# A change to a kernel

A Trainium2 kernel in Tile for eight cores. Each change is traced through the code before it is run; then its result is given, and at the end why.

## The inputs

From the reference program:

~~~python
kernel_name = 'mk_macaron_d1_jaxref_r8_89667c'
~~~

The reference program's inputs, by name, type and shape, before any split over the cores:

~~~text
L0_attn_hidden_states: bfloat16 [2, 2048, 256]
L0_attn_residual: bfloat16 [2, 256, 256]
L0_attn_W_in: bfloat16 [256, 1344]
L0_attn_conv_w: bfloat16 [768, 4]
L0_attn_conv_b: bfloat16 [768]
L0_attn_A_log: bfloat16 [64]
L0_attn_D: bfloat16 [64]
L0_attn_dt_bias: bfloat16 [64]
L0_attn_norm_w: bfloat16 [512]
L0_attn_W_out: bfloat16 [512, 256]
L0_attn_mup_vector: bfloat16 [1344]
L0_ffn_w1: bfloat16 [704, 256]
L0_ffn_w2: bfloat16 [704, 256]
L0_ffn_w3: bfloat16 [256, 704]
~~~

## The kernel

This version passes the check below.

~~~python
import numpy as np
import ml_dtypes
import concourse.tile as tile
import concourse.bass as bass
from concourse import mybir
ACT = mybir.ActivationFunctionType
OP = mybir.AluOpType
BF = mybir.dt.bfloat16
F32 = mybir.dt.float32
AX = mybir.AxisListType
NT = 4
HT = [128] * 5 + [64]
LN_EPS = 1e-5
def input_shard_spec():
    return {}
def _consts():
    r = np.arange(128)
    R, M = r[:, None], r[None, :]
    blkR, blkM = R // 32, M // 32
    cols = []
    ident = (R == M)
    cols += [ident, -1.0 * ident]
    cols.append(M == (R % 8) * 16 + R // 8)
    for i in (1, 2, 3):
        cols.append((R > M) & (R < 32 * i))
    cols.append(R > M)
    cols.append((blkR == blkM) & (R <= M))
    cols.append(R <= M)
    cols.append(np.ones((128, 128)))
    cols.append(blkR < blkM)
    cols.append((R % 32) <= np.arange(32)[None, :])
    for t in range(32):
        cols.append((blkR == blkM) & (R > M) & (R % 32 <= t))
    return np.concatenate([np.asarray(c, np.float32) for c in cols], axis=1).astype(ml_dtypes.bfloat16)
def kernel(tc, ins, outs):
    nc = tc.nc
    g = {k.replace("L0_attn_", "").replace("L0_ffn_", ""): v for k, v in ins.items()}
    out = outs[0]
    cn = _consts()
    NCC = cn.shape[1]
    cdram = nc.inline_tensor(cn, name="kconst")
    msk = np.zeros((8, 4), np.float32)
    for c in range(8):
        for i in (1, 2, 3):
            msk[c, i - 1] = 1.0 if (c % 4) >= i else 0.0
    zdram = nc.inline_tensor(np.zeros((1, 8192), ml_dtypes.bfloat16), name="kzero")
    mdram = nc.inline_tensor(msk, name="kmask")
    x_flat = g["hidden_states"][:, :, :].rearrange("b t d -> (b t) d")
    from contextlib import ExitStack
    es = ExitStack()
    with es:
        sb = es.enter_context(tc.sbuf_pool(name="sb", bufs=1))
        wk = es.enter_context(tc.sbuf_pool(name="wk", bufs=2))
        pff = es.enter_context(tc.psum_pool(name="pff", bufs=3))
        ptp = es.enter_context(tc.psum_pool(name="ptp", bufs=2))
        pmm = es.enter_context(tc.psum_pool(name="pmm", bufs=3))
        def FF(shape):
            return pff.tile(shape, F32, name="ff")
        def TP(shape):
            return ptp.tile(shape, F32, name="tp")
        def MM(shape):
            return pmm.tile(shape, F32, name="mm")
        nc.scalar.preload_act_table_set("silu_and_others")
        pid = nc.gpsimd.partition_id()
        warm = sb.tile([128, 512], BF, name="warm")
        nc.vector.memset(warm[:], 0.0)
        pwarm = FF([128, 512])
        for i in range(15):
            nc.tensor.matmul(pwarm[:], warm[:, 0:128], warm[:], start=True, stop=True)
        w1 = sb.tile([128, 6, 256], BF, name="w1")
        w2 = sb.tile([128, 6, 256], BF, name="w2")
        w3 = sb.tile([128, 2, 704], BF, name="w3")
        for w in (w1, w2):
            nc.gpsimd.memset(w[64:128, 5, :], 0.0)
        xt = sb.tile([128, NT, 256], BF, name="xt")
        xh = sb.tile([3, 256], BF, name="xh")
        cst = sb.tile([128, NCC], BF, name="cst")
        NC0 = 1440
        dma = nc.sync.dma_start
        dma(out=w1[:, 0:5, :], in_=g["w1"][0:640, :].rearrange("(i p) d -> p i d", p=128))
        dma(out=w1[0:64, 5, :], in_=g["w1"][640:704, :])
        nc.scalar.dma_start(out=w2[:, 0:5, :], in_=g["w2"][0:640, :].rearrange("(i p) d -> p i d", p=128))
        nc.scalar.dma_start(out=w2[0:64, 5, :], in_=g["w2"][640:704, :])
        dma(out=cst[:, 0:384], in_=cdram[:, 0:384])
        nc.gpsimd.dma_start(out=xt[:], in_=x_flat[bass.ds(pid * 512, 512), :].rearrange("(j p) d -> p j d", p=128))
        dma(out=w3[:], in_=g["w3"][:, :].rearrange("(k p) h -> p k h", p=128))
        nc.gpsimd.dma_start(out=xh[:], in_=x_flat[bass.ds((pid * 512 + 4093) % 4096, 3), :])
        m4 = sb.tile([128, 4], F32, name="m4")
        nc.gpsimd.dma_start(out=m4[:], in_=mdram[bass.ds(pid, 1), :].to_broadcast([128, 4]))
        wi = sb.tile([128, 2, 1344], BF, name="wi")
        cb = sb.tile([128, 46], BF, name="cb")
        dma(out=cb[:, 10:34], in_=g["conv_w"][:, :].rearrange("(i p) k -> p i k", p=128))
        dma(out=wi[:], in_=g["W_in"][:, :].rearrange("(k p) c -> p k c", p=128))
        dma(out=cb[:, 0:10], in_=g["mup_vector"][0:1280].rearrange("(i p) -> p i", p=128))
        dma(out=cb[:, 34:36], in_=g["conv_b"][512:768].rearrange("(i p) -> p i", p=128))
        dma(out=cb[:, 36:40], in_=g["norm_w"][:].rearrange("(i p) -> p i", p=128))
        dma(out=cb[0:64, 40:41], in_=g["mup_vector"][1280:1344].unsqueeze(1))
        dma(out=cb[0:64, 41:42], in_=g["dt_bias"][:].unsqueeze(1))
        dma(out=cb[0:64, 42:43], in_=g["A_log"][:].unsqueeze(1))
        rows = sb.tile([1, 512], BF, name="rows")
        dma(out=rows[:], in_=g["conv_b"][0:512].unsqueeze(0))
        dma(out=cst[:, 384:NC0], in_=cdram[:, 384:NC0])
        dvec = sb.tile([128, 64], BF, name="dvec")
        dma(out=dvec[:], in_=g["D"][:].unsqueeze(0).to_broadcast([128, 64]))
        wo = sb.tile([128, 4, 256], BF, name="wo")
        wosrc = g["W_out"][:, :].rearrange("(h4 hg q) d -> q hg h4 d", h4=4, q=8)
        for q in range(8):
            dma(out=wo[16 * q:16 * q + 16, :, :], in_=wosrc[q])
        dma(out=cst[:, NC0:], in_=cdram[:, NC0:])
        def C(i, n=1):
            return cst[:, 128 * i:128 * (i + n)]
        ident, nident, PM = C(0), C(1), C(2)
        MX, ME, MB, MT, ONES, MOFF = [C(3), C(4), C(5)], C(6), C(7), C(8), C(9), C(10)
        TRI = cst[:, 1408:1440]
        MD = [cst[:, 1440 + 128 * t:1568 + 128 * t] for t in range(32)]
        ones32 = sb.tile([128, 128], F32, name="ones32")
        nc.vector.memset(ones32[:], 1.0)
        accs = sb.tile([128, 5], F32, name="accs")
        nc.vector.memset(accs[:], 0.0)
        mhalf = sb.tile([128, 4], F32, name="mhalf")
        nc.vector.memset(mhalf[:], -0.5)
        def keep_busy(rhs, n):
            pk = MM([128, 512])
            for _ in range(n):
                nc.tensor.matmul(pk[:, 0:rhs.shape[-1]], ident, rhs, start=True, stop=True)
        def lnorm(src, n, dst):
            st = wk.tile([128, 6], F32, name="lnst", bufs=5)
            mv = wk.tile([128, 2], F32, name="lnmv", bufs=5)
            rs = wk.tile([128, 1], F32, name="lnrs", bufs=5)
            nc.vector.bn_stats(st[0:n, :], src)
            nc.vector.bn_aggr(mv[0:n, :], st[0:n, :])
            nc.vector.tensor_scalar(rs[0:n, :], mv[0:n, 1:2], LN_EPS, None, OP.add)
            with tc.high_priority():
                nc.gpsimd.tensor_tensor(rs[0:n, :], rs[0:n, :], mhalf[0:n, 0:1], OP.pow)
            nc.vector.tensor_scalar(dst, src, mv[0:n, 0:1], rs[0:n, :], OP.subtract, OP.mult)
        def c4(ap):
            return ap.rearrange("p (h4 q hg) -> p h4 q hg", h4=4, q=8)
        def n4(ap):
            return ap.rearrange("p (h4 hg q) -> p h4 q hg", h4=4, q=8)
        def lnT(j, src, dstT, off, P):
            xn = wk.tile([128, 256], BF, name="xn", bufs=4)
            lnorm(src, 128, xn[:])
            pt = P([128, 2, 128])
            for k in range(2):
                nc.tensor.matmul(pt[:, k, :], xn[:, 128 * k:128 * k + 128], ident, start=True, stop=True)
            nc.scalar.copy(dstT[:, :, off + 128 * j:off + 128 * j + 128], pt[:])
        thr = sb.tile([128, 3, 2], F32, name="thr")
        qq = sb.tile([128, 6, 1536], BF, name="qq", tag="big")
        qa = [qq[:, i, :] for i in range(3)]
        qb = [qq[:, 3 + i, :] for i in range(3)]
        w1f = w1[:].rearrange("p a b -> p (a b)")
        w2f = w2[:].rearrange("p a b -> p (a b)")
        w3f = w3[:].rearrange("p a b -> p (a b)")
        def thresholds(i, acc):
            gp = MM([128, 1])
            for n, a in enumerate(acc):
                nc.tensor.matmul(gp[:], ones32[:], accs[:, a:a + 1], start=(n == 0), stop=(n == len(acc) - 1))
            sc = 0.5 / (704.0 * 256.0)
            nc.vector.tensor_scalar(thr[:, i, 0:1], gp[:], sc, 0.5e-8, OP.mult, OP.add)
            nc.vector.tensor_scalar(thr[:, i, 1:2], gp[:], -sc, -0.5e-8, OP.mult, OP.add)
        def quant(i, flat, n):
            a, b = qa[i], qb[i]
            nc.vector.tensor_scalar(a[:, 0:n], flat, thr[:, i, 0:1], None, OP.is_gt)
            nc.vector.tensor_scalar(b[:, 0:n], flat, thr[:, i, 1:2], None, OP.is_lt)
            return a, b
        w1T = sb.tile([128, 2, 704], BF, name="w1T")
        w2T = sb.tile([128, 2, 704], BF, name="w2T")
        w3T = sb.tile([128, 6, 256], BF, name="w3T")
        xnT = sb.tile([128, 2, 515], BF, name="xnT")
        def t12(a, b, dst):
            a3 = a.rearrange("p (i d) -> p i d", d=256)
            b3 = b.rearrange("p (i d) -> p i d", d=256)
            for k in range(2):
                pts = [FF([128, 512]), FF([128, 512])]
                for i in range(6):
                    o = pts[i // 4][:, 128 * (i % 4):128 * (i % 4) + HT[i]]
                    n = HT[i]
                    nc.tensor.matmul(o, a3[0:n, i, 128 * k:128 * k + 128], ident[0:n, 0:n], start=True, stop=False)
                    nc.tensor.matmul(o, b3[0:n, i, 128 * k:128 * k + 128], nident[0:n, 0:n], start=False, stop=True)
                nc.scalar.copy(dst[:, k, 0:512], pts[0][:])
                nc.scalar.copy(dst[:, k, 512:704], pts[1][:, 0:192])
        st0 = sb.tile([128, NT, 6], F32, name="st0")
        mv0 = sb.tile([128, NT, 2], F32, name="mv0")
        rs0 = sb.tile([128, NT], F32, name="rs0")
        junk = wk.tile([128, 1536], BF, name="junk", bufs=1)
        def xn1(j):
            xn = wk.tile([128, 256], BF, name="xn", bufs=4)
            nc.vector.tensor_scalar(xn[:], xt[:, j, :], mv0[:, j, 0:1], rs0[:, j:j + 1], OP.subtract, OP.mult)
            pt = TP([128, 2, 128])
            for k in range(2):
                nc.tensor.matmul(pt[:, k, :], xn[:, 128 * k:128 * k + 128], ident, start=True, stop=True)
            nc.scalar.copy(xnT[:, :, 3 + 128 * j:131 + 128 * j], pt[:])
        with tc.manual_schedule(engines={mybir.EngineType.DVE, mybir.EngineType.Activation, mybir.EngineType.Pool}):
            nc.scalar.activation(junk[:, 0:768], w1f[:, 0:768], ACT.Abs, accum_out=accs[:, 0:1])
            nc.vector.tensor_reduce(accs[:, 1:2], w1f[:, 768:1536], AX.X, OP.add, apply_absolute_value=True)
            nc.scalar.activation(junk[:, 0:768], w2f[:, 0:768], ACT.Abs, accum_out=accs[:, 2:3])
            nc.vector.tensor_reduce(accs[:, 3:4], w2f[:, 768:1536], AX.X, OP.add, apply_absolute_value=True)
            nc.scalar.activation(junk[:, 0:1408], w3f, ACT.Abs, accum_out=accs[:, 4:5])
            thresholds(0, [0, 1])
            keep_busy(xt[:, 0, :], 10)
            a, b = quant(0, w1f, 1536)
            t12(a, b, w1T)
            for j in range(NT):
                nc.vector.bn_stats(st0[:, j, :], xt[:, j, :])
            for j in range(NT):
                nc.vector.bn_aggr(mv0[:, j, :], st0[:, j, :])
            nc.vector.tensor_scalar(rs0[:], mv0[:, :, 1], LN_EPS, None, OP.add)
            nc.gpsimd.tensor_tensor(rs0[:], rs0[:], mhalf[:], OP.pow)
            thresholds(1, [2, 3])
            a, b = quant(1, w2f, 1536)
            xn1(0)
            xn1(1)
            t12(a, b, w2T)
            thresholds(2, [4])
            a, b = quant(2, w3f, 1408)
            xn1(2)
            xn1(3)
            xnh = wk.tile([3, 256], BF, name="xnh", bufs=1)
            lnorm(xh[:], 3, xnh[:])
            pt = TP([128, 2, 128])
            for k in range(2):
                nc.tensor.matmul(pt[:, k, 0:3], xnh[:, 128 * k:128 * k + 128], ident[0:3, 0:3], start=True, stop=True)
            nc.scalar.copy(xnT[:, :, 0:3], pt[:, :, 0:3])
            colh = sb.tile([64, 3], F32, name="colh")
            nc.gpsimd.tensor_copy(colh[:], cb[0:64, 40:43])
            ebase = sb.tile([64, 1], F32, name="ebase")
            nc.gpsimd.memset(ebase[:], float(np.e))
            expa = sb.tile([64, 1], F32, name="expa")
            nc.gpsimd.tensor_tensor(expa[:], ebase[:], colh[:, 2:3], OP.pow)
            wz = sb.tile([128, 2, 512], BF, name="wz")
            for k in range(2):
                nc.gpsimd.tensor_copy(c4(wz[:, k, :]), n4(wi[:, k, 0:512]))
            cbr = sb.tile([128, 512], BF, name="cbr")
            nc.vector.memset(cbr[:], 0.0)
            nc.gpsimd.tensor_copy(c4(cbr[0:1, :]), n4(rows[:]))
        def ffn(xT, off, hg, hf, mid=None):
            cs = 256 * hf
            for i in range(6):
                if mid and i == 2:
                    mid()
                n = HT[i]
                pb = FF([128, 2, 256])
                for q, wT in ((0, w1T), (1, w2T)):
                    for k in range(2):
                        nc.tensor.matmul(pb[0:n, q, :], wT[:, k, 128 * i:128 * i + n],
                                         xT[:, k, off + cs:off + cs + 256], start=(k == 0), stop=(k == 1))
                th = wk.tile([128, 256], BF, name="th", bufs=4)
                nc.scalar.activation(th[0:n, :], pb[0:n, 0, :], ACT.Tanh, scale=0.5)
                nc.vector.scalar_tensor_tensor(hg[0:n, i, cs:cs + 256], th[0:n, :], 1.0, pb[0:n, 1, :], OP.add, OP.mult)
        def down(hg, cs, m):
            po = MM([128, 256])
            for i in range(6):
                n = HT[i]
                nc.tensor.matmul(po[0:m, :], hg[0:n, i, cs:cs + m], w3T[0:n, i, :], start=(i == 0), stop=(i == 5))
            return po
        def w3_transposes():
            a3 = a[:, 0:1408].rearrange("p (k h) -> p k h", k=2)
            b3 = b[:, 0:1408].rearrange("p (k h) -> p k h", k=2)
            for i2 in range(3):
                pt = MM([128, 2, 256])
                for ii in range(2):
                    i = 2 * i2 + ii
                    n = HT[i]
                    for k in range(2):
                        o = pt[0:n, ii, 128 * k:128 * k + 128]
                        nc.tensor.matmul(o, a3[:, k, 128 * i:128 * i + n], ident, start=True, stop=False)
                        nc.tensor.matmul(o, b3[:, k, 128 * i:128 * i + n], nident, start=False, stop=True)
                if i2 < 2:
                    nc.scalar.copy(w3T[:, 2 * i2:2 * i2 + 2, :], pt[:])
                else:
                    nc.scalar.copy(w3T[:, 4, :], pt[:, 0, :])
                    nc.scalar.copy(w3T[0:64, 5, :], pt[0:64, 1, :])
        hg = sb.tile([128, 6, 515], BF, name="hg")
        x1 = sb.tile([128, NT, 256], F32, name="x1")
        x2T = sb.tile([128, 2, 515], BF, name="x2T")
        def down1(j):
            po = down(hg, 128 * j, 128)
            nc.vector.scalar_tensor_tensor(x1[:, j, :], po[:], 0.25, xt[:, j, :], OP.mult, OP.add)
            lnT(j, x1[:, j, :], x2T, 3, TP)
        ffn(xnT, 3, hg, 0, w3_transposes)
        down1(0)
        down1(1)
        phh = MM([128, 2, 6, 3])
        for q, wT in ((0, w1T), (1, w2T)):
            for i in range(6):
                n = HT[i]
                for k in range(2):
                    nc.tensor.matmul(phh[0:n, q, i, :], wT[:, k, 128 * i:128 * i + n], xnT[:, k, 0:3],
                                     start=(k == 0), stop=(k == 1))
        thh = wk.tile([128, 6, 3], BF, name="thh", bufs=1)
        for p0, p1, i0, i1 in ((0, 128, 0, 5), (0, 64, 5, 6)):
            nc.scalar.activation(thh[p0:p1, i0:i1, :], phh[p0:p1, 0, i0:i1, :], ACT.Tanh, scale=0.5)
            nc.vector.scalar_tensor_tensor(hg[p0:p1, i0:i1, 512:515], thh[p0:p1, i0:i1, :], 1.0, phh[p0:p1, 1, i0:i1, :], OP.add, OP.mult)
        poh = down(hg, 512, 3)
        x1h = wk.tile([3, 256], F32, name="x1h", bufs=1)
        nc.vector.scalar_tensor_tensor(x1h[:], poh[0:3, :], 0.25, xh[:], OP.mult, OP.add)
        xnh2 = wk.tile([3, 256], BF, name="xnh2", bufs=1)
        lnorm(x1h[:], 3, xnh2[:])
        nc.vector.tensor_scalar(xnh2[:], xnh2[:], m4[0:3, 0:1], None, OP.mult)
        pt = TP([128, 2, 128])
        for k in range(2):
            nc.tensor.matmul(pt[:, k, 0:3], xnh2[:, 128 * k:128 * k + 128], ident[0:3, 0:3], start=True, stop=True)
        nc.scalar.copy(x2T[:, :, 0:3], pt[:, :, 0:3])
        ffn(xnT, 3, hg, 1)
        cols = sb.tile([128, 40], F32, name="cols")
        nc.vector.tensor_scalar(cols[:], hg[:, 0, 0:40], 0.0, None, OP.mult)
        nc.vector.tensor_tensor(cols[:], cols[:], cb[:, 0:40], OP.add)
        pcol = MM([128, 8])
        nc.tensor.matmul(pcol[:, 0:4], PM, cb[:, 0:4], start=True, stop=True)
        nc.tensor.matmul(pcol[:, 4:8], PM, cb[:, 36:40], start=True, stop=True)
        colp = sb.tile([128, 8], F32, name="colp")
        nc.vector.tensor_copy(colp[:], pcol[:])
        diag = sb.tile([128, 6, 4, 128], BF, name="diag")
        for i in (4, 5, 0, 1, 2, 3):
            for t in range(4):
                nc.scalar.activation(diag[:, i, t, :], PM if i < 4 else ident, ACT.Copy, scale=cols[:, 10 + 4 * i + t:11 + 4 * i + t])
        xc = sb.tile([128, NT, 4, 512], BF, name="xc", tag="xc")
        dma(out=xc[:].rearrange("p a b c -> p (a b c)"), in_=zdram[:, :].to_broadcast([128, NT * 2048]))
        ev = sb.tile([128, 11, 576], BF, name="ev")
        dma(out=ev[:, 0:3, :].rearrange("p a b -> p (a b)"), in_=zdram[:, 0:1728].to_broadcast([128, 1728]))
        raw = sb.tile([128, 6, 515], BF, name="raw")
        sz = sb.tile([128, 4, 512], BF, name="sz")
        xs = sb.tile([128, NT, 512], BF, name="xs")
        bs = sb.tile([128, 2, 512], BF, name="bs")
        dtu = sb.tile([64, 512], F32, name="dtu")
        def rawh():
            pth = MM([128, 6, 3])
            for i in range(6):
                for k in range(2):
                    nc.tensor.matmul(pth[:, i, :], wi[:, k, 512 + 128 * i:640 + 128 * i], x2T[:, k, 0:3], start=(k == 0), stop=(k == 1))
            nc.vector.tensor_tensor(raw[:, :, 0:3], pth[:], cols[:, 4:10].unsqueeze(2).to_broadcast([128, 6, 3]), OP.mult)
        def proj_raw(hf):
            cs = 3 + 256 * hf
            for pr in (2, 0, 1):
                pc = FF([128, 2, 256])
                for ii in range(2):
                    i = 2 * pr + ii
                    for k in range(2):
                        nc.tensor.matmul(pc[:, ii, :], wi[:, k, 512 + 128 * i:640 + 128 * i], x2T[:, k, cs:cs + 256], start=(k == 0), stop=(k == 1))
                    nc.vector.tensor_scalar(raw[:, i, cs:cs + 256], pc[:, ii, :], cols[:, 4 + i:5 + i], None, OP.mult)
        def proj_dt():
            pdt = TP([64, 512])
            for k in range(2):
                nc.tensor.matmul(pdt[:], wi[:, k, 1280:1344], x2T[:, k, 3:515], start=(k == 0), stop=(k == 1))
            nc.scalar.activation(dtu[:], pdt[:], ACT.Softplus, scale=colh[:, 0:1], bias=colh[:, 1:2])
        def proj_z(hf):
            cs, ds = 3 + 256 * hf, slice(256 * hf, 256 * hf + 256)
            for pr in range(2):
                pc = FF([128, 2, 256])
                for ii in range(2):
                    h4 = 2 * pr + ii
                    for k in range(2):
                        nc.tensor.matmul(pc[:, ii, :], wz[:, k, 128 * h4:128 * h4 + 128], x2T[:, k, cs:cs + 256], start=(k == 0), stop=(k == 1))
                    nc.scalar.activation(sz[:, h4, ds], pc[:, ii, :], ACT.Silu, scale=colp[:, h4:h4 + 1])
        def conv_bc(hf):
            ds = slice(256 * hf, 256 * hf + 256)
            pc = MM([128, 2, 256])
            for i in range(2):
                for t in range(4):
                    nc.tensor.matmul(pc[:, i, :], diag[:, 4 + i, t, :], raw[:, 4 + i, 256 * hf + t:256 * hf + t + 256], start=(t == 0), stop=(t == 3))
                nc.scalar.activation(bs[:, i, ds], pc[:, i, :], ACT.Silu, bias=cols[:, 34 + i:35 + i])
        def conv_x(j):
            pc = MM([128, 4, 128])
            nc.tensor.matmul(pc[:].rearrange("p a b -> p (a b)"), ONES, cbr[:], start=True, stop=False, skip_group_check=True)
            for h4 in range(4):
                for t in range(4):
                    nc.tensor.matmul(pc[:, h4, :], raw[:, h4, 128 * j + t:128 * j + t + 128], diag[:, h4, t, :],
                                     start=False, stop=(h4 == 3 and t == 3), skip_group_check=True)
            nc.scalar.activation(xs[:, j, :], pc[:].rearrange("p a b -> p (a b)"), ACT.Silu)
        def dt_path():
            nc.vector.tensor_scalar(dta[:, 0, :], dtu[:], expa[:], -1.0, OP.mult, OP.mult)
            nc.vector.tensor_copy(dta[:, 1, :], dtu[:])
            pta = TP([128, 2, NT, 64])
            for v in range(2):
                for j in range(NT):
                    nc.tensor.matmul(pta[:, v, j, :], dta[:, v, 128 * j:128 * j + 128], ident[0:64, 0:64], start=True, stop=True)
            nc.vector.tensor_copy(adt[:], pta[:])
        def bT():
            pbt = TP([128, NT, 128])
            for j in range(NT):
                nc.tensor.matmul(pbt[:, j, :], bs[:, 0, 128 * j:128 * j + 128], ident, start=True, stop=True)
            return pbt[:]
        won = sb.tile([128, 4, 256], BF, name="won")
        bt = sb.tile([128, NT, 128], BF, name="bt")
        dta = sb.tile([64, 2, 512], BF, name="dta")
        adt = sb.tile([128, 2, NT, 64], BF, name="adt")
        ab, dtb = adt[:, 0], adt[:, 1]
        E = sb.tile([128, 8, NT, 64], BF, name="E")
        msg = sb.tile([128, 576], BF, name="msg")
        abf = ab.rearrange("p j h -> p (j h)")
        msets = (None, ME, MX[0], MX[1], MX[2], MB, ONES, MT)
        EEND, EE, EX, EB, EDEC, ET = 0, 1, (2, 3, 4), 5, 6, 7
        def decay_sets(half):
            pe = FF([128, 2, NT, 64])
            for s in range(2):
                m = msets[2 * half + s]
                if m is None:
                    o = pe[:, s, :, :].rearrange("p j h -> p (j h)")
                    nc.tensor.matmul(o, ME, abf, start=True, stop=False, skip_group_check=True)
                    for n in (1, 2, 3):
                        nc.tensor.matmul(o[:, 0:256 - 64 * n], ONES, abf[:, 64 * n:256], start=False, stop=(n == 3), skip_group_check=True)
                else:
                    nc.tensor.matmul(pe[:, s, :, :].rearrange("p j h -> p (j h)"), m, abf, start=True, stop=True)
            nc.scalar.activation(E[:, 2 * half:2 * half + 2, :, :], pe[:], ACT.Exp)
        def bc(ap64):
            return ap64.rearrange("p (h4 hg) -> p h4 hg", h4=4).unsqueeze(2).to_broadcast([128, 4, 8, 16])
        def sc(e, j):
            return bc(E[:, e, j, :])
        down1(2)
        down1(3)
        for h4 in range(4):
            nc.scalar.activation(won[:, h4, :], wo[:, h4, :], ACT.Copy, scale=colp[:, 4 + h4:5 + h4])
        with tc.manual_schedule(engines={mybir.EngineType.Activation}):
            proj_raw(0)
            rawh()
            keep_busy(x2T[:, 0, 3:259], 12)
            proj_dt()
            dt_path()
            conv_bc(0)
            conv_x(0)
            conv_x(1)
            proj_raw(1)
            proj_z(0)
            conv_bc(1)
            conv_x(2)
            conv_x(3)
            proj_z(1)
            nc.vector.tensor_copy(bt[:], bT())
            decay_sets(0)
            ptot = TP([128, 64])
            for j in range(NT):
                nc.tensor.matmul(ptot[:], ONES, ab[:, j, :], start=(j == 0), stop=(j == NT - 1))
            nc.scalar.copy(msg[:, 512:576], ptot[:])
            decay_sets(1)
            decay_sets(2)
        dtx = sb.tile([128, NT, 512], BF, name="dtx")
        T = sb.tile([128, NT, 512], BF, name="T")
        G = sb.tile([128, NT, 64, 32], BF, name="G", tag="big")
        cbd = [sb.tile([128, 32], BF, name=f"cbd{j}") for j in range(NT)]
        cbo = [sb.tile([128, 128], BF, name=f"cbo{j}") for j in range(NT)]
        dxs = [sb.tile([128, 512], BF, name=f"dx{j}") for j in range(NT)]
        y2s = [sb.tile([128, 512], BF, name=f"y2_{j}") for j in range(NT)]
        yds = [sb.tile([128, 512], BF, name=f"yd{j}") for j in range(NT)]
        x2 = sb.tile([128, NT, 256], F32, name="x2")
        x3T = sb.tile([128, 2, 515], BF, name="x3T")
        po, ptile, xes, pw, mv3, rs3, rst = ({} for _ in range(7))
        def f_dtx(j):
            nc.vector.tensor_tensor(c4(dtx[:, j, :]), c4(xs[:, j, :]), bc(dtb[:, j, :]), OP.mult)
            for c in range(4):
                dma(out=xc[32 * c:32 * c + 32, j, c, :], in_=dtx[32 * c:32 * c + 32, j, :])
            nc.gpsimd.tensor_tensor(c4(dxs[j][:]), c4(xs[:, j, :]), bc(dvec[:]), OP.mult)
        def f_cb(j):
            ts = slice(128 * j, 128 * j + 128)
            pcb = TP([128, 160])
            for c in range(4):
                cs = slice(128 * j + 32 * c, 128 * j + 32 * c + 32)
                nc.tensor.matmul(pcb[32 * c:32 * c + 32, 0:32], bs[:, 0, cs], bs[:, 1, cs], start=True, stop=True, tile_position=(0, 32 * c))
            nc.tensor.matmul(pcb[:, 32:160], bs[:, 0, ts], bs[:, 1, ts], start=True, stop=True)
            nc.vector.tensor_tensor(cbd[j][:], pcb[:, 0:32], TRI, OP.mult)
            nc.vector.tensor_tensor(cbo[j][:], pcb[:, 32:160], MOFF, OP.mult)
        def f_msg():
            pm = MM([128, 512])
            for j in range(NT):
                xm = wk.tile([128, 512], BF, name="si", bufs=4)
                nc.vector.tensor_tensor(c4(xm[:]), c4(dtx[:, j, :]), sc(EEND, j), OP.mult)
                nc.tensor.matmul(pm[:], bt[:, j, :], xm[:], start=(j == 0), stop=(j == NT - 1))
            return pm
        def f_xe(j):
            xes[j] = wk.tile([128, 512], BF, name="xe", bufs=3)
            nc.vector.tensor_tensor(c4(xes[j][:]), c4(dtx[:, j, :]), sc(EE, j), OP.mult)
        def f_T(j):
            ps = MM([128, 512])
            nc.tensor.matmul(ps[:], bt[:, j, :], xes[j][:], start=True, stop=False)
            td = wk.tile([128, 512], BF, name="td")
            nc.vector.tensor_tensor(c4(td[:]), c4(T[:, j, :]), sc(EDEC, j), OP.mult)
            nc.tensor.matmul(ps[:], ident, td[:], start=False, stop=True)
            nc.scalar.copy(T[:, j + 1, :], ps[:])
        def gexp(hf, q0, q1):
            for q in range(q0, q1):
                pd = FF([128, 4, 128])
                for t in range(4):
                    nc.tensor.matmul(pd[:, t, :], MD[4 * q + t], abf[:, 128 * hf:128 * hf + 128], start=True, stop=True)
                nc.scalar.activation(G[:, 2 * hf:2 * hf + 2, :, 4 * q:4 * q + 4].rearrange("p j h t -> p t (j h)"), pd[:], ACT.Exp)
        def f_xi(j):
            xis = [dtx[:, j, :]]
            for i in (1, 2, 3):
                xi = wk.tile([128, 512], BF, name="xi", bufs=9)
                (nc.gpsimd if j >= 2 else nc.vector).tensor_tensor(c4(xi[:]), c4(dtx[:, j, :]), sc(EX[i - 1], j), OP.mult)
                xis.append(xi[:])
            po[j] = MM([128, 512])
            for i in (3, 2, 1, 0):
                nc.tensor.matmul(po[j][32 * i:32 * i + 32, :], cbo[j][:, 32 * i:32 * i + 32], xis[i], start=True, stop=True, tile_position=(0, 32 * i))
        def f_y2(j):
            src = po[j][:]
            if j == 3:
                nc.scalar.copy(y2s[j][:], src)
                src = y2s[j][:]
            nc.vector.tensor_tensor(c4(y2s[j][:]), c4(src), sc(EB, j), OP.mult)
        def f_G(j):
            (nc.gpsimd if j == 3 else nc.vector).tensor_tensor(G[:, j], G[:, j], cbd[j][:].unsqueeze(1).to_broadcast([128, 64, 32]), OP.mult)
            py = MM([128, 4, 8, 16])
            for hgi in range(16):
                for h4 in range(4):
                    rhs = xc[:, j, :, 128 * h4:128 * h4 + 128].rearrange("p c (q g) -> p c q g", g=16)[:, :, :, hgi]
                    nc.tensor.matmul(py[32 * h4:32 * h4 + 32, :, :, hgi], G[:, j, 16 * h4 + hgi, :], rhs,
                                     start=True, stop=True, tile_position=(0, 32 * h4))
            nc.scalar.copy(yds[j][:], py[:].rearrange("p a b c -> p (a b c)"))
        pv = nc.vector.partition_id()
        wv = sb.tile([128, 3, 64], F32, name="wv")
        wvb = sb.tile([128, 3, 64], BF, name="wvb")
        A = lambda i: ev[:, bass.ds(pv + (3 - i), 1), 512:576].rearrange("p a f -> p (a f)")
        nc.vector.memset(wv[:, 0, :], 0.0)
        def f_wv():
            nc.vector.tensor_copy(wv[:, 1, :], A(1))
            nc.vector.tensor_tensor(wv[:, 2, :], wv[:, 1, :], A(2), OP.add)
            nc.scalar.activation(wv[:], wv[:], ACT.Exp)
        def f_sin():
            for i in range(3):
                nc.vector.tensor_scalar(wvb[:, i, :], wv[:, i, :], m4[:, i:i + 1], None, OP.mult)
            psi = TP([128, 512])
            for i in (1, 2, 3):
                si = wk.tile([128, 512], BF, name="si", bufs=4)
                nc.vector.tensor_tensor(c4(si[:]), c4(ev[:, bass.ds(pv + (3 - i), 1), 0:512].rearrange("p a f -> p (a f)")), bc(wvb[:, i - 1, :]), OP.mult)
                nc.tensor.matmul(psi[:], ident, si[:], start=(i == 1), stop=(i == 3))
            nc.scalar.copy(T[:, 0, :], psi[:])
        pcs, y3s = {}, {}
        def f_sd(j):
            ts = slice(128 * j, 128 * j + 128)
            pcs[j] = MM([128, 512])
            nc.tensor.matmul(pcs[j][:], bs[:, 1, ts], T[:, j, :], start=True, stop=True)
        def f_y3(j):
            y3 = wk.tile([128, 512], BF, name="y3", bufs=3)
            y3s[j] = y3
            nc.vector.tensor_tensor(c4(y3[:]), c4(pcs[j][:]), sc(ET, j), OP.mult)
            ptile[j] = FF([128, 4, 128])
            first = True
            for src in (dxs[j], y2s[j], y3):
                for h4 in range(4):
                    nc.tensor.matmul(ptile[j][:, h4, :], src[:, 128 * h4:128 * h4 + 128], ident, start=first, stop=False, skip_group_check=True)
                    first = False
            for c in range(4):
                nc.tensor.matmul(ptile[j][:, :, 32 * c:32 * c + 32], yds[j][:, 128 * c:128 * c + 128], ident.rearrange("p (h t) -> p h t", h=4),
                                 start=False, stop=(c == 3), skip_group_check=True)
        def f_gT(j):
            ts = slice(128 * j, 128 * j + 128)
            gT = wk.tile([128, 4, 128], BF, name="gT")
            nc.vector.tensor_tensor(gT[:], ptile[j][:], sz[:, :, ts], OP.mult)
            sq = wk.tile([128, 4, 128], BF, name="sq")
            nc.scalar.activation(sq[:], gT[:], ACT.Square)
            pw[j] = TP([128, 512])
            for i in range(6):
                nc.tensor.matmul(pw[j][:, 384:512], ident, y3s[j][:, 0:128], start=True, stop=True, skip_group_check=True)
            for h4 in range(4):
                nc.tensor.matmul(pw[j][:, 0:256], gT[:, h4, :], won[:, h4, :], start=(h4 == 0), stop=(h4 == 3))
            for h4 in range(4):
                nc.tensor.matmul(pw[j][:, 256:257], sq[:, h4, :], cst[:, 128 * 9:128 * 9 + 1], start=(h4 == 0), stop=(h4 == 3))
        def f_rst(j):
            rst[j] = wk.tile([128, 2], F32, name="rst", bufs=4)
            nc.vector.tensor_scalar(rst[j][:, 0:1], pw[j][:, 256:257], 1.0 / 512.0, LN_EPS, OP.mult, OP.add)
            nc.gpsimd.tensor_tensor(rst[j][:, 1:2], rst[j][:, 0:1], mhalf[:, 0:1], OP.pow)
        def f_x2(j):
            nc.vector.scalar_tensor_tensor(x2[:, j, :], pw[j][:, 0:256], rst[j][:, 1:2], x1[:, j, :], OP.mult, OP.add)
            st = wk.tile([128, 6], F32, name="lnst", bufs=5)
            mv3[j] = wk.tile([128, 2], F32, name="lnmv", bufs=5)
            rs3[j] = wk.tile([128, 2], F32, name="rs3", bufs=4)
            nc.vector.bn_stats(st[:], x2[:, j, :])
            nc.vector.bn_aggr(mv3[j][:], st[:])
            nc.vector.tensor_scalar(rs3[j][:, 0:1], mv3[j][:, 1:2], LN_EPS, None, OP.add)
            nc.gpsimd.tensor_tensor(rs3[j][:, 0:1], rs3[j][:, 0:1], mhalf[:, 0:1], OP.pow)
        def f_xn(j):
            nc.vector.scalar_tensor_tensor(rs3[j][:, 1:2], mv3[j][:, 0:1], -1.0, rs3[j][:, 0:1], OP.mult, OP.mult)
            xn = wk.tile([128, 256], BF, name="xn", bufs=4)
            nc.scalar.activation(xn[:], x2[:, j, :], ACT.Identity, scale=rs3[j][:, 0:1], bias=rs3[j][:, 1:2])
            pt = MM([128, 2, 128])
            for k in range(2):
                nc.tensor.matmul(pt[:, k, :], xn[:, 128 * k:128 * k + 128], ident, start=True, stop=True)
            nc.scalar.copy(x3T[:, :, 128 * j:128 * j + 128], pt[:])
        with tc.manual_schedule(engines={mybir.EngineType.DVE, mybir.EngineType.Pool, mybir.EngineType.Activation}):
            for j in range(NT):
                f_dtx(j)
                f_cb(j)
            keep_busy(xs[:, 3, :], 8)
            pm = f_msg()
            f_xe(0)
            nc.vector.tensor_copy(msg[:, 0:512], pm[:])
            with tc.collective(replica_groups=[list(range(8))], shared_outs=[ev[:]], sems=1) as cc:
                (recv,) = cc.sems
                cc.remote_dma_broadcast_einops(ev[:, 3:11, :], msg[:], remote_sem=recv, repeat="R p f -> S p R f")
                cc.wait_inc(recv, 16, acquire=[ev[:]])
            gexp(0, 0, 8)
            f_xe(1)
            f_xe(2)
            f_xi(0)
            f_xi(1)
            f_xi(2)
            decay_sets(3)
            gexp(1, 0, 3)
            f_G(0)
            f_wv()
            f_y2(0)
            gexp(1, 3, 6)
            f_G(1)
            f_sin()
            f_sd(0)
            f_y2(1)
            gexp(1, 6, 8)
            f_T(0)
            f_y2(2)
            f_xi(3)
            f_y3(0)
            f_sd(1)
            f_y2(3)
            f_gT(0)
            f_T(1)
            f_y3(1)
            f_G(2)
            f_sd(2)
            f_gT(1)
            f_T(2)
            f_rst(0)
            f_x2(0)
            f_y3(2)
            f_rst(1)
            f_G(3)
            f_sd(3)
            f_gT(2)
            f_xn(0)
            f_x2(1)
            f_y3(3)
            f_rst(2)
            f_xn(1)
            f_gT(3)
            f_x2(2)
            f_rst(3)
            f_xn(2)
            f_x2(3)
            f_xn(3)
        hg2 = sb.tile([128, 6, 515], BF, name="hg")
        oview = out[:, :, :].rearrange("b t d -> (b t) d").rearrange("(r j p) d -> j p r d", r=8, j=NT)
        fin = sb.tile([128, NT, 256], BF, name="fin")
        eos = sb.tile([128, NT, 8, 256], BF, name="eos", tag="xc")
        def ffn2(c0, n):
            for i in range(6):
                m = HT[i]
                pb = FF([128, 2, 256])
                for q, wT in ((0, w1T), (1, w2T)):
                    for k in range(2):
                        nc.tensor.matmul(pb[0:m, q, 0:n], wT[:, k, 128 * i:128 * i + m], x3T[:, k, c0:c0 + n], start=(k == 0), stop=(k == 1))
                th = wk.tile([128, 256], BF, name="th", bufs=4)
                nc.scalar.activation(th[0:m, 0:n], pb[0:m, 0, 0:n], ACT.Tanh, scale=0.5)
                nc.vector.scalar_tensor_tensor(hg2[0:m, i, c0:c0 + n], th[0:m, 0:n], 1.0, pb[0:m, 1, 0:n], OP.add, OP.mult)
        with tc.collective(replica_groups=[list(range(8))], shared_outs=[eos[:]], sems=4) as cc:
            def down2(j):
                po = down(hg2, 128 * j, 128)
                nc.vector.scalar_tensor_tensor(fin[:, j, :], po[:], 0.25, x2[:, j, :], OP.mult, OP.add)
                eo = eos[:, j]
                cc.remote_dma_broadcast_einops(eo, fin[:, j, :], remote_sem=cc.sems[j], repeat="R p f -> S p R f")
            def store(j):
                cc.wait_inc(cc.sems[j], 16, acquire=[eos[:, j]])
                nc.sync.dma_start(out=oview[j], in_=eos[:, j])
            ffn2(0, 256)
            down2(0)
            down2(1)
            ffn2(256, 128)
            ffn2(384, 128)
            store(0)
            down2(2)
            store(1)
            down2(3)
            store(2)
            store(3)
~~~

## The check

Each version is built for the chip and then run in the instruction-level simulator with its race detector on. The run must end, and the outputs must be finite and agree with the reference within bounds. A version can fail by a data race, a semaphore race, a deadlock, NaN or inf, wrong values, a read of memory that it has not written, or a refusal by the build. The simulator fills memory that was never written with NaN and refuses most reads of bytes that still belong to an earlier tile. Tile gives a tile its slot at its first write; tiles of one tag take their slots in the order in which the code first writes them, while other ready work may be reordered; a deadlock over slots is found when the kernel is built. The race detector takes semaphore waits and drains, with what follows from them, as order. Queue order serves between TensorE's matmuls and transposes, except in the row-tile case below; on another engine it does not order a compute instruction's write after an earlier compute instruction's read, whatever the distance. It also counts as data races, when nothing orders them, two engines on one PSUM bank and 32-partition quadrant, reads included; two matmuls from different row tiles of one tiling mode into one bank and quadrant; and two Pool instructions in which different Q7 cores both read or both write the same 16 partitions, the cores being counted from each operand's start partition. A wait on an engine's compute instruction covers its earlier compute instructions. Most reads of SBUF or PSUM bytes last written under another tensor's name are refused, padding included.

## Change 1, to the kernel above

~~~diff
--- before.py
+++ after.py
@@ -498,6 +498,7 @@
             nc.vector.tensor_tensor(c4(y2s[j][:]), c4(src), sc(EB, j), OP.mult)
         def f_G(j):
             (nc.gpsimd if j == 3 else nc.vector).tensor_tensor(G[:, j], G[:, j], cbd[j][:].unsqueeze(1).to_broadcast([128, 64, 32]), OP.mult)
+        def f_Gy(j):
             py = MM([128, 4, 8, 16])
             for hgi in range(16):
                 for h4 in range(4):
@@ -532,6 +533,8 @@
             y3 = wk.tile([128, 512], BF, name="y3", bufs=3)
             y3s[j] = y3
             nc.vector.tensor_tensor(c4(y3[:]), c4(pcs[j][:]), sc(ET, j), OP.mult)
+        def f_pt(j):
+            y3 = y3s[j]
             ptile[j] = FF([128, 4, 128])
             first = True
             for src in (dxs[j], y2s[j], y3):
@@ -596,10 +599,12 @@
             decay_sets(3)
             gexp(1, 0, 3)
             f_G(0)
+            f_Gy(0)
             f_wv()
             f_y2(0)
             gexp(1, 3, 6)
             f_G(1)
+            f_Gy(1)
             f_sin()
             f_sd(0)
             f_y2(1)
@@ -608,25 +613,31 @@
             f_y2(2)
             f_xi(3)
             f_y3(0)
+            f_pt(0)
             f_sd(1)
-            f_y2(3)
-            f_gT(0)
+            f_G(2)
+            f_G(3)
             f_T(1)
             f_y3(1)
-            f_G(2)
+            f_pt(1)
+            f_gT(0)
             f_sd(2)
+            f_y2(3)
+            f_T(2)
             f_gT(1)
-            f_T(2)
             f_rst(0)
+            f_Gy(2)
+            f_y3(2)
+            f_pt(2)
+            f_sd(3)
             f_x2(0)
-            f_y3(2)
             f_rst(1)
-            f_G(3)
-            f_sd(3)
+            f_y3(3)
             f_gT(2)
+            f_x2(1)
+            f_Gy(3)
+            f_pt(3)
             f_xn(0)
-            f_x2(1)
-            f_y3(3)
             f_rst(2)
             f_xn(1)
             f_gT(3)
~~~

### Trace

1. Hunks in order.
 - `f_G` loses its tail: the `py` MM tile, 64 matmuls and the copy to `yds[j]` become `f_Gy(j)`.
 - `f_y3` loses its tail: the `ptile[j]` FF tile and 16 transposing matmuls become `f_pt(j)`, with `y3 = y3s[j]`.
 - The calls for j=0 and 1 get `f_Gy` directly after `f_G`.
 - The later calls are reordered: `f_G(2)` and `f_G(3)` move up; `f_y2(3)`, `f_gT(0)`, `f_Gy(2)`, `f_Gy(3)`, `f_pt(3)`, `f_x2` and `f_T(2)` shift. Tags touched include mm (3), ff (3), tp (2), and wk tags y3, gT, sq, td. No shape, index or semaphore line changes.

2. New names. `f_Gy` uses `j`, `xc`, `G`, `yds` and its own `py`. `f_pt` needs `y3s[j]`, set by `y3s[j] = y3` in `f_y3(j)`. In the new list y3 precedes pt for j=0, 1, 2 and 3, so no lookup fails. `f_gT(j)` reads `ptile[j]` and `y3s[j]`: pt(0)→gT(0), pt(1)→gT(1), pt(2)→gT(2), pt(3)→gT(3). All are in order.

3. Is every operand of `f_pt` written first? `yds[0]` and `yds[1]` come from Gy(0) and Gy(1), well before. pt(2) follows Gy(2), and pt(3) follows Gy(3). `y2s[2]` is from `f_y2(2)`, before `f_y3(0)`; `y2s[3]` is from `f_y2(3)`, before `f_T(2)`. Nothing is read before its writer in program order, so Tile sees each as a read after write.

4. Does `f_G(2)` or `f_G(3)` run ahead of its G half? `gexp(1,0,3)`, `gexp(1,3,6)` and `gexp(1,6,8)` write all 32 t values of j=2,3, and the last is called before `f_T(0)`. Both multiplies follow it. `cbd[2]` and `cbd[3]` come from `f_cb`. G(3) is on Pool, in SBUF, every operand starting at partition 0, so each Q7 core keeps its own 16 partitions. The PE reader in Gy(3) gets a Tile semaphore.

5. mm slots: can a first write wait on something behind it? The sequence is po0, po1, po2, py0, py1, pcs0, ps0, po3, pcs1, ps1, pcs2, ps2, py2, pcs3, py3, then the `f_xn` pts. py0 needs po0, freed by `f_y2(0)` on DVE. The DVE work ahead of it (`f_G(0)` and the copy and add in `f_wv`) does not need py0; the Exp behind the yds copy is on ACT. No cycle there.

6. Middle, with the harsher assumption of strict rotation: pcs0 takes po2's slot and waits for `f_y2(2)`; the DVE line ahead of that, the td multiply of T[0], needs psi, not pcs0. ps0 takes py0's, po3 takes py1's, pcs1 takes pcs0's (freed by y3(0)), and ps1 takes ps0's. pcs2 takes po3's, freed by the ACT copy in `f_y2(3)`. Ahead of that copy on ACT stand the copy of T[2] and the Square of gT(0), neither needing pcs2. On DVE, y3(1) and gT(0) do not either.

7. End of the mm list: ps2 takes pcs1's slot (freed by y3(1)); py2 takes ps1's; pcs3 takes pcs2's, freed by `f_y3(2)`, listed before `f_sd(3)`. py3 takes ps2's, freed by the copy of T[3]; the xn pts take py2's, pcs3's and py3's, freed by the yds[2] copy, y3(3) and the yds[3] copy. Any-free allocation is only looser. The list drains.

8. ff: ptile0 and ptile1 open before gT(0), two of three slots, directly ahead of them only gexp tiles that ACT drains. ptile2 follows gT(1), and ptile3 follows gT(2). In the written order at most two are live.

9. tp: psi, pw0, pw1, pw2, pw3. pw2 in gT(2) needs pw0 free: `f_rst(0)` and `f_x2(0)` precede it. pw3 in gT(3) needs pw1 free: `f_rst(1)` and `f_x2(1)` precede it. Moving `f_x2(1)` earlier still leaves it after `f_rst(1)`.

10. wk y3 has 3 buffers: y3(3) needs the last reader of y3(0), the filler matmuls of gT(0), listed earlier and waiting only for a tp slot long free. gT and sq have two: gT(2) needs pw0's matmuls done, which x2(0) already required. td: T(2) reuses T(0)'s, whose reader feeds T[1].

11. Pool order: xi(3), G(3), then the pow of rst(0). G(3) needs only gexp and cbd, so the pow is delayed, not blocked. The T chain still runs T(0), sd(1), T(1), sd(2), T(2), sd(3).

12. PSUM: py, ptile and po each keep their own tile and bank. The column-tiled matmuls use row 0 of the array throughout, so no row-tile pair shares a bank. ptile's single `start=first` still comes first, and its accumulation chain is intact; the Trainium skill says a second first_mm would clear the bank's bits, and none is added.

13. Weighing: every producer precedes its consumer, and no slot wait points forward on a manually ordered engine. Under step 6's assumption of strict rotation, the riskiest access is pcs2's write into the slot of po3, closed by `nc.scalar.copy(y2s[j][:], src)`, which depends on nothing later. The forecast is a pass.

Verdict before the run: it passes the check (chance of passing: 91 in 100).

### Result

The version passed the check.

## Why change 1 passed

A near version read memory that it had not written, or went out of bounds:

~~~text
concourse.bass_interp.WorkerFailure: Worker process crashed during simulation: 1 (exit code 1), 2 (exit code 1), 3 (exit code 1), 4 (exit code 1), 5 (exit code 1), 6 (exit code 1), 7 (exit code 1), 8 (exit code 1)
Worker 1 raised RuntimeError: Attempt to read data for sbuf tensor yd3_933 (id: 120) accessed memory that's uninitialized
(The other workers' errors are in this exception's `raised`, and on stderr.)
~~~

From that version to this one:

~~~diff
--- before.py
+++ after.py
@@ -534,4 +534,6 @@
             y3s[j] = y3
             nc.vector.tensor_tensor(c4(y3[:]), c4(pcs[j][:]), sc(ET, j), OP.mult)
+        def f_pt(j):
+            y3 = y3s[j]
             ptile[j] = FF([128, 4, 128])
             first = True
@@ -612,4 +614,5 @@
             f_xi(3)
             f_y3(0)
+            f_pt(0)
             f_sd(1)
             f_G(2)
@@ -617,4 +620,5 @@
             f_T(1)
             f_y3(1)
+            f_pt(1)
             f_gT(0)
             f_sd(2)
@@ -625,4 +629,5 @@
             f_Gy(2)
             f_y3(2)
+            f_pt(2)
             f_sd(3)
             f_x2(0)
@@ -632,4 +637,5 @@
             f_x2(1)
             f_Gy(3)
+            f_pt(3)
             f_xn(0)
             f_rst(2)
~~~

The split could most easily have broken at the transposes of j=3. `f_y3(3)` now stands before `f_Gy(3)`, and the only write of `yds[3]` is `nc.scalar.copy(yds[j][:], py[:].rearrange("p a b c -> p (a b c)"))` in `f_Gy`. The matmuls that take `yds[j][:, 128 * c:128 * c + 128]` moved into `f_pt`, and `f_pt(3)` comes directly after `f_Gy(3)`, so the read has a writer ahead of it.

The near version has no `f_pt`. Its matmuls remained in `f_y3`, so `f_y3(3)` read `yds[3]` before `f_Gy(3)` wrote it. The message names that buffer, `yd3_933`, as "uninitialized". For j=2 the same body was harmless, because `f_Gy(2)` precedes `f_y3(2)`.

The deciding rule is Tile's, and the message bears it out: dependencies follow the order in which the code writes accesses, and a read written ahead of its buffer's first write has no producer to wait for.

The trace in hindsight. The forecast was right. Step 3 decided it: "pt(3) follows Gy(3)" covers the very buffer in the near version's message.

Step 13 is false in "no slot wait points forward on a manually ordered engine". When `py0` comes to its first write, the three mm slots are held by po0, po1 and po2, and the first release is in `f_y2(0)`, a DVE call listed after `f_Gy(0)`. Step 5 had this right, and showed no cycle. Step 13 also ranked pcs2's slot as the riskiest access; the near run points to `yds[3]`.

The pass settles the slot doubts of steps 5 to 10 for this build. Chip behaviour was not run.

To carry over. When a function is split so that its halves can be scheduled apart, list for each moved read the call that first writes that buffer for every index, and check that it comes earlier in the written order, above all for the last index.
